# A change to a kernel

A Trainium2 kernel in Tile for eight cores. Each change is traced through the code before it is run; then its result is given, and at the end why.

## The inputs

From the reference program:

~~~python
kernel_name = 'mk_adj_preln_d2_adj_512_122af1'
def setup_float32(seed: int = 0):
    np.random.seed(seed)
    _w = jnp.asarray
    def _rec_inputs():
        import jax
        import jax.numpy as jnp
        _gk = jax.random.key(0)
        x = -0.0002928 + 1 * jax.random.normal(jax.random.fold_in(_gk, 1), (3327, 512), jnp.float32)
        _a = jax.random.bernoulli(jax.random.fold_in(_gk, 2), 0.00480914, (3327, 3327))
        _a = jnp.logical_or(_a, jnp.swapaxes(_a, -1, -2))
        _a = jnp.logical_or(_a, jnp.eye(3327, dtype=bool))
        _af = _a.astype(jnp.float32)
        _af = _af * jax.random.uniform(jax.random.fold_in(_gk, 3), (3327, 3327), jnp.float32, 0.05, 5.41998)
        adj = _af
        return x, adj
    x, adj = _rec_inputs()
    def _L0_gnn_setup():
        import jax, jax.numpy as jnp
        import numpy as np
        N = 8192
        D = 512
        key = jax.random.key(0)
        ks = jax.random.split(key, 6)
        s = 1.0 / np.sqrt(D)
        return {'x': jax.random.normal(ks[0], (N, D), jnp.float32), 'spatial_encoding': jax.random.normal(ks[1], (N, N), jnp.float32), 'edge_encoding': jax.random.normal(ks[2], (N, N), jnp.float32), 'Wq': jax.random.normal(ks[3], (D, D), jnp.float32) * s, 'bq': jnp.zeros((D,), jnp.float32), 'Wk': jax.random.normal(ks[4], (D, D), jnp.float32) * s, 'bk': jnp.zeros((D,), jnp.float32), 'Wv': jax.random.normal(ks[5], (D, D), jnp.float32) * s, 'bv': jnp.zeros((D,), jnp.float32)}
    _L0_gnn_all = _L0_gnn_setup()
    _L0_gnn_in = {k: v for k, v in _L0_gnn_all.items() if k in ('Wq', 'bq', 'Wk', 'bk', 'Wv', 'bv', )}
    del _L0_gnn_all
    def _L1_gnn_setup():
        import jax, jax.numpy as jnp
        import numpy as np
        N = 4096
        D_IN = 512
        D_OUT = 512
        key = jax.random.key(0)
        k1, k2, k3 = jax.random.split(key, 3)
        X = jax.random.normal(k1, (N, D_IN), dtype=jnp.float32)
        A = jax.random.uniform(k2, (N, N), dtype=jnp.float32)
        W = jax.random.normal(k3, (D_OUT, D_IN), dtype=jnp.float32) * (1.0 / np.sqrt(D_IN))
        return {'X': X, 'A': A, 'W': W}
    _L1_gnn_all = _L1_gnn_setup()
    _L1_gnn_in = {k: v for k, v in _L1_gnn_all.items() if k in ('W', )}
    del _L1_gnn_all
    return {
        "x": x,
        "adj": adj,
        "L0_gnn_Wq": _L0_gnn_in["Wq"],
        "L0_gnn_bq": _L0_gnn_in["bq"],
        "L0_gnn_Wk": _L0_gnn_in["Wk"],
        "L0_gnn_bk": _L0_gnn_in["bk"],
        "L0_gnn_Wv": _L0_gnn_in["Wv"],
        "L0_gnn_bv": _L0_gnn_in["bv"],
        "L1_gnn_W": _L1_gnn_in["W"],
    }
def setup_inputs():
    return {k: jnp.asarray(v).astype(jnp.bfloat16) for k, v in setup_float32(0).items()}
~~~

## The kernel

This version passes the check below.

~~~python
import concourse.bass as bass
from concourse import mybir
from concourse.masks import make_identity
BF = mybir.dt.bfloat16
F32 = mybir.dt.float32
AF = mybir.ActivationFunctionType
ALU = mybir.AluOpType
AX = mybir.AxisListType
P = 128
N = 3327
D = 512
KD = 4
NT = 26
MI = 416
EPS = 1e-5
GROUP = [list(range(8))]
ISZ = [128, 128, 128, 32]
IOF = [0, 128, 256, 384]
GA = [(0, 256), (256, 160)]
ZI = [[0, 1], [2, 3]]
def input_shard_spec():
    return {}
def jcol(n):
    if n < 24:
        return 128 * (3 * (n % 8) + n // 8)
    return 3072 if n == 24 else 3199
def kk(n):
    return 127 if n == 24 else 128
def kernel(tc, ins, outs):
    nc = tc.nc
    x, adj = ins["x"], ins["adj"]
    out = outs[0]
    scale = 1.0 / (float(D) ** 0.5)
    with (
        tc.sbuf_pool(name="big", bufs=1) as big,
        tc.sbuf_pool(name="cst", bufs=1) as cst,
        tc.sbuf_pool(name="wrk", bufs=2) as wrk,
        tc.psum_pool(name="ps", bufs=8) as ps,
        tc.manual_schedule(),
    ):
        def psum(shape, dt=F32):
            return ps.tile(shape, dt, tag="ps", name="pst")
        wq = cst.tile([P, KD, D], BF, name="wq", tag="W0")
        nc.sync.dma_start(out=wq[:], in_=ins["L0_gnn_Wq"][:, :].rearrange("(k p) d -> p k d", p=P))
        ident = cst.tile([P, P], BF, name="ident")
        make_identity(nc, ident[:])
        pid = nc.partition_id()
        xo = cst.tile([P, 4, D], BF, name="xo")
        nc.scalar.dma_start(out=xo[:, 0, :], in_=x[bass.ds(pid * 384, 128), :])
        nc.scalar.preload_act_table_set("natural_log_exp_and_others")
        wks = cst.tile([P, KD, 64], BF, name="wks")
        nc.sync.dma_start(out=wks[:], in_=ins["L0_gnn_Wk"][:, bass.ds(pid * 64, 64)].rearrange("(k p) d -> p k d", p=P))
        bq = cst.tile([P, KD], BF, name="bq")
        nc.sync.dma_start(out=bq[:], in_=ins["L0_gnn_bq"][:].rearrange("(k p) -> p k", p=P))
        nc.sync.dma_start(out=xo[:, 1:3, :], in_=x[bass.ds(pid * 384 + 128, 256), :].rearrange("(t p) d -> p t d", p=P))
        nc.sync.dma_start(out=xo[0:16, 3, :], in_=x[bass.ds(pid * 16 + 3072, 16), :])
        nc.sync.dma_start(out=xo[16:32, 3, :], in_=x[bass.ds(pid * 16 + 3199, 16), :])
        an = big.tile([P, 4, N], BF, name="an", tag="B")
        ccs = [(0, 768), (768, 768), (1536, 768), (2304, 1023)]
        def adjload(ci):
            c0, cw = ccs[ci]
            a = nc.sync.dma_start(
                out=an[:, 0:3, c0:c0 + cw],
                in_=adj[bass.ds(pid * 384, 384), c0:c0 + cw].rearrange("(t p) d -> p t d", p=P),
            )
            return a
        def adjload_rem():
            nc.sync.dma_start(out=an[0:16, 3, :], in_=adj[bass.ds(pid * 16 + 3072, 16), :])
            nc.sync.dma_start(out=an[16:32, 3, :], in_=adj[bass.ds(pid * 16 + 3199, 16), :])
        adjload(0)
        ones = cst.tile([P, 1], BF, name="ones")
        nc.vector.memset(ones[:], 1.0)
        epst = cst.tile([P, 1], F32, name="epst")
        nc.vector.memset(epst[:], EPS)
        class LN:
            def __init__(self, src, n, dst):
                self.src, self.n, self.dst = src, n, dst
                self.st = wrk.tile([P, 6], F32, name="st", bufs=4)
                self.mv = wrk.tile([P, 2], F32, name="mv", bufs=4)
                self.rs = wrk.tile([P, 1], F32, name="rs", bufs=4)
                self.nb = wrk.tile([P, 1], F32, name="nb", bufs=4)
            def S(self):
                n = self.n
                nc.vector.bn_stats(out=self.st[:n], in_=self.src)
                nc.vector.bn_aggr(out=self.mv[:n], in_=self.st[:n])
            def R(self):
                n = self.n
                nc.scalar.activation(out=self.rs[:n], in_=self.mv[:n, 1:2], func=AF.Ln, bias=epst[:n])
                nc.scalar.activation(out=self.rs[:n], in_=self.rs[:n], func=AF.Exp, scale=-0.5)
            def N(self):
                n = self.n
                nc.vector.scalar_tensor_tensor(out=self.nb[:n], in0=self.mv[:n, 0:1], scalar=-1.0, in1=self.rs[:n], op0=ALU.mult, op1=ALU.mult)
                nc.scalar.activation(out=self.dst, in_=self.src, func=AF.Relu, scale=self.rs[:n], bias=self.nb[:n])
        ho = cst.tile([P, 4, D], BF, name="ho", tag="HO")
        hto = cst.tile([P, 3, KD, P], BF, name="hto", tag="W3")
        htor = cst.tile([P, KD, 32], BF, name="htor")
        hts = [big.tile([P, 8, D], BF, name=f"ht{s}", tag=f"A{s}") for s in range(3)]
        has = [big.tile([P, 8, D], BF, name=f"ha{s}", tag=f"H{s}") for s in range(3)]
        hr = big.tile([P, 2, D], BF, name="hr", tag="R0")
        at = big.tile([P, NT, MI], BF, name="at")
        gs = cst.tile([P, KD, D], BF, name="gs", tag="GS")
        gown = cst.tile([P, 320], BF, name="gown")
        nc.gpsimd.memset(gown[:], 0.0)
        gall = big.tile([P, 8, 320], BF, name="gall", tag="W1")
        crow = cst.tile([1, D], BF, name="crow")
        cb = cst.tile([P, KD], F32, name="cb")
        qts = [cst.tile([P, KD, w], BF, name=f"qt{g}", tag=f"Q{g}") for g, (_, w) in enumerate(GA)]
        sst = big.tile([P, NT, MI], F32, name="sst", tag="C")
        hrt = big.tile([P, 2, KD, P], BF, name="hrt", tag="R1")
        htcopy = []
        def hT_own(t):
            n = ISZ[t]
            pt = psum([P, KD, P], BF)
            for k in range(KD):
                nc.tensor.transpose(pt[:, k, :n], ho[:n, t, k * P:(k + 1) * P], ident[:n, :n])
            dst = hto[:, t] if t < 3 else htor[:]
            htcopy.append(nc.vector.tensor_copy(out=dst, in_=pt[:, :, :n]))
        def G():
            pg = psum([P, KD, 64])
            for m in range(KD):
                for k in range(KD):
                    nc.tensor.matmul(pg[:, m, :], lhsT=wq[:, k, m * P:(m + 1) * P], rhs=wks[:, k, :], start=(k == 0), stop=(k == KD - 1))
            pc = psum([1, 64])
            for k in range(KD):
                nc.tensor.matmul(pc[:], lhsT=bq[:, k:k + 1], rhs=wks[:, k, :], start=(k == 0), stop=(k == KD - 1))
            return pg, pc
        def gcopy(pg, pc):
            nc.vector.tensor_copy(out=gown[:, 0:256], in_=pg[:].rearrange("p a b -> p (a b)"))
            nc.vector.tensor_copy(out=gown[0:1, 256:320], in_=pc[:])
        def Gin():
            nc.vector.tensor_copy(out=gs[:].rearrange("p k (r f) -> p k r f", r=8), in_=gall[:, :, 0:256].rearrange("p r (k f) -> p k r f", k=KD))
            nc.vector.tensor_copy(out=crow[:].rearrange("p (r f) -> p r f", r=8), in_=gall[0:1, :, 256:320])
        def cvec():
            pc = psum([P, KD])
            for m in range(KD):
                nc.tensor.matmul(pc[:, m:m + 1], lhsT=crow[:, m * P:(m + 1) * P], rhs=ones[0:1, :], start=True, stop=True)
            nc.vector.tensor_scalar(out=cb[:], in0=pc[:], scalar1=scale, scalar2=None, op0=ALU.mult)
        def qp(g, then=lambda: None):
            for m in range(KD):
                pq = psum([P, GA[g][1]])
                for k in range(KD):
                    w = gs[:, k, m * P:(m + 1) * P]
                    if g == 0:
                        nc.tensor.matmul(pq[:].rearrange("p (t i) -> p t i", t=2), lhsT=w, rhs=hto[:, 0:2, k, :], start=(k == 0), stop=(k == KD - 1))
                    else:
                        nc.tensor.matmul(pq[:, 0:P], lhsT=w, rhs=hto[:, 2, k, :], start=(k == 0), stop=(k == KD - 1))
                if g == 1:
                    for k in range(KD):
                        nc.tensor.matmul(pq[:, P:P + 32], lhsT=gs[:, k, m * P:(m + 1) * P], rhs=htor[:, k, :], start=(k == 0), stop=(k == KD - 1))
                if m == 0:
                    then()
                nc.scalar.activation(out=qts[g][:, m, :], in_=pq[:], func=AF.Identity, scale=scale, bias=cb[:, m:m + 1])
        def adjT(n, eng):
            pa = psum([P, 2, 384], BF)
            for u in range(2):
                c0 = jcol(n + u)
                for i in range(3):
                    nc.tensor.transpose(pa[:, u, IOF[i]:IOF[i] + P], an[:, i, c0:c0 + P], ident[:])
            if eng == "a":
                nc.scalar.copy(out=at[:, n:n + 2, 0:384], in_=pa[:])
            else:
                nc.vector.tensor_copy(out=at[:, n:n + 2, 0:384], in_=pa[:])
        def adjT_rem():
            pa = psum([P, NT, 32], BF)
            for n in range(NT):
                c0 = jcol(n)
                nc.tensor.transpose(pa[:, n, :], an[:32, 3, c0:c0 + P], ident[:32, :32])
            nc.vector.tensor_copy(out=at[:, :, 384:416], in_=pa[:])
        def hT(n, k):
            if n < 24:
                return hts[n // 8][:, n % 8, k * P:(k + 1) * P]
            return hrt[:, n - 24, k, :]
        mxs = [cst.tile([P, 2, 256], BF, name="mx0"), cst.tile([P, 3, 160], BF, name="mx1")]
        def scores(g, n0, cnt):
            g0, w = GA[g]
            pS = psum([P, cnt, w])
            for u in range(cnt):
                for k in range(KD):
                    nc.tensor.matmul(pS[:, u, :], lhsT=hT(n0 + u, k), rhs=qts[g][:, k, :], start=(k == 0), stop=(k == KD - 1))
            dst = sst[:, n0:n0 + cnt, g0:g0 + w]
            nc.vector.scalar_tensor_tensor(out=dst, in0=at[:, n0:n0 + cnt, g0:g0 + w], scalar=2.0, in1=pS[:], op0=ALU.mult, op1=ALU.add)
            cp = nc.gpsimd.tensor_copy if g else nc.scalar.copy
            if n0 == 0:
                cp(out=mxs[g][:], in_=dst)
            else:
                sb = wrk.tile([P, cnt, w], BF, name="sb", tag="sb", bufs=3)
                cp(out=sb[:], in_=dst)
                flush_max(g)
                pend[g].append((cnt, sb))
        pend = [[], []]
        def flush_max(g):
            while pend[g]:
                cnt, sb = pend[g].pop()
                nc.vector.tensor_tensor(out=mxs[g][:, :cnt], in0=mxs[g][:, :cnt], in1=sb[:], op=ALU.max)
        mcs = cst.tile([P, 4], BF, name="mcs")
        mbs = [cst.tile([P, 1, w], F32, name=f"mb{g}") for g, (_, w) in enumerate(GA)]
        def max_f(g):
            flush_max(g)
            m = mxs[g]
            nc.vector.tensor_tensor(out=m[:, 0, :], in0=m[:, 0, :], in1=m[:, 1, :], op=ALU.max)
            if g == 1:
                nc.vector.tensor_tensor(out=m[:, 0, :], in0=m[:, 0, :], in1=m[:, 2, :], op=ALU.max)
        def max_t(g):
            w = GA[g][1]
            m = mxs[g]
            pm = psum([P, 2, P], BF)
            for q, i in enumerate(ZI[g]):
                z = ISZ[i]
                nc.tensor.transpose(pm[:z, q, :], m[:, 0, q * P:q * P + z], ident[:])
            if g == 0:
                nc.vector.reduce_max(out=mcs[:, 0:2], in_=pm[:], axis=AX.X)
            else:
                nc.vector.reduce_max(out=mcs[:, 2:3], in_=pm[:, 0, :], axis=AX.X)
                nc.vector.reduce_max(out=mcs[:32, 3:4], in_=pm[:32, 1, :], axis=AX.X)
        def max_b(g):
            pb = psum([P, GA[g][1]])
            for q, i in enumerate(ZI[g]):
                z = ISZ[i]
                nc.tensor.matmul(pb[:, q * P:q * P + z], lhsT=mcs[:z, i:i + 1].to_broadcast([z, P]), rhs=ident[:z, :z], start=True, stop=True)
            nc.scalar.copy(out=mbs[g][:, 0, :], in_=pb[:])
        pT = big.tile([P, NT, MI], BF, name="pT", tag="B")
        def expo(g, n0, cnt, eng=nc.vector):
            g0, w = GA[g]
            dd = wrk.tile([P, 2, 256], F32, name="dd", tag="dd", bufs=3)
            dv = dd[:].rearrange("p a b -> p (a b)")[:, :cnt * w].rearrange("p (a b) -> p a b", a=cnt)
            eng.tensor_tensor(out=dv, in0=sst[:, n0:n0 + cnt, g0:g0 + w], in1=mbs[g][:].to_broadcast([P, cnt, w]), op=ALU.subtract)
            nc.scalar.activation(out=pT[:, n0:n0 + cnt, g0:g0 + w], in_=dv, func=AF.Exp)
        GB = [(n, min(3, NT - n)) for n in range(0, NT, 3)]
        with tc.collective(replica_groups=GROUP, sems=8, shared_outs=[gall[:]] + [h[:] for h in hts] + [h[:] for h in has] + [hr[:]]) as cc:
            pw = psum([P, P])
            def warm(c):
                for _ in range(c):
                    nc.tensor.matmul(pw[:], lhsT=ident[:], rhs=ident[:], start=True, stop=True)
            warm(32)
            cc_inc = {}
            def send_hT(t):
                cc_inc["t", t] = cc.remote_dma_broadcast_einops(hts[t][:], hto[:, t].rearrange("p k i -> p (k i)"), remote_sem=cc.sems[t], repeat="R p f -> S p R f")
            L = [LN(xo[:ISZ[t], t, :], ISZ[t], ho[:ISZ[t], t, :]) for t in range(4)]
            L[0].S()
            L[0].R()
            L[0].N()
            gcopy(*G())
            gi = cc.remote_dma_broadcast_einops(gall[:], gown[:], remote_sem=cc.sems[7], repeat="R p f -> S p R f")
            L[1].S()
            L[1].R()
            warm(8)
            hT_own(0)
            send_hT(0)
            def after(ci, i):
                tc.add_manual_dep(adjload(ci).ins, i.ins.name, mybir.DependencyInfo(mybir.DependencyClass.Sync, mybir.DependencyReason.DATA), reason="behind a send")
            after(1, htcopy[0])
            after(2, htcopy[0])
            L[1].N()
            L[2].S()
            L[2].R()
            L[2].N()
            warm(16)
            hT_own(1)
            send_hT(1)
            after(3, htcopy[1])
            cc.wait_inc(cc.sems[7], gi, acquire=[gall[:]])
            Gin()
            adjload_rem()
            L[3].S()
            L[3].R()
            L[3].N()
            adjT(0, "v")
            hT_own(2)
            send_hT(2)
            adjT(8, "a")
            adjT(16, "v")
            hT_own(3)
            warm(8)
            ra = cc.remote_dma_broadcast_einops(hr[:, 0, :], ho[0:16, 3, :], remote_sem=cc.sems[6], repeat="R p f -> S (R p) f")
            rb = cc.remote_dma_broadcast_einops(hr[:, 1, :], ho[16:32, 3, :], remote_sem=cc.sems[6], repeat="R p f -> S (R p) f")
            hi = [cc.remote_dma_broadcast_einops(has[s][:], ho[:, s, :], remote_sem=cc.sems[3 + s], repeat="R p f -> S p R f") for s in range(3)]
            for s in range(3):
                cc.wait_inc(cc.sems[s], cc_inc["t", s], acquire=[hts[s][:]])
            cc.wait_inc(cc.sems[6], ra + rb, acquire=[hr[:]])
            for s in range(3):
                cc.wait_inc(cc.sems[3 + s], hi[s], acquire=[has[s][:]])
        qp(0, cvec)
        scores(0, 0, 2)
        for s in range(3):
            adjT(8 * s + 2, "va"[s % 2])
        for s in range(3):
            adjT(8 * s + 4, "va"[s % 2])
        scores(0, 2, 2)
        qp(1)
        for s in range(3):
            adjT(8 * s + 6, "va"[s % 2])
        scores(0, 4, 2)
        adjT(24, "a")
        for n in range(6, 24, 2):
            if n == 20:
                for u in range(2):
                    pt = psum([P, KD, P], BF)
                    for k in range(KD):
                        nc.tensor.transpose(pt[:, k, :], hr[:, u, k * P:(k + 1) * P], ident[:])
                    nc.vector.tensor_copy(out=hrt[:, u], in_=pt[:])
            scores(0, n, 2)
        scores(0, 24, 2)
        adjT_rem()
        wown = cst.tile([P, D], BF, name="wown", tag="U1")
        nc.sync.dma_start(out=wown[0:64, :], in_=ins["L0_gnn_Wv"][bass.ds(pid * 64, 64), :])
        nc.sync.dma_start(out=wown[64:128, :], in_=ins["L1_gnn_W"][bass.ds(pid * 64, 64), :])
        wto = cst.tile([P, D], BF, name="wto", tag="U0")
        wta = cst.tile([P, 8, D], BF, name="wta", tag="GS")
        bv = cst.tile([P, D], BF, name="bv")
        nc.sync.dma_start(out=bv[:], in_=ins["L0_gnn_bv"][:].partition_broadcast(P))
        dg = cst.tile([P, 4, P], BF, name="dg")
        nc.gpsimd.memset(dg[:], 0.0)
        for t in range(3):
            nc.sync.dma_start(out=dg[:, t, :], in_=adj[bass.ds(pid * 384 + 128 * t, 128), bass.ds(pid * 384 + 128 * t, 128)])
        nc.sync.dma_start(out=dg[0:16, 3, 0:16], in_=adj[bass.ds(pid * 16 + 3072, 16), bass.ds(pid * 16 + 3072, 16)])
        nc.sync.dma_start(out=dg[16:32, 3, 16:32], in_=adj[bass.ds(pid * 16 + 3199, 16), bass.ds(pid * 16 + 3199, 16)])
        def wtrans():
            pw = psum([P, KD, P], BF)
            for k in range(KD):
                nc.tensor.transpose(pw[:, k, :], wown[:, k * P:(k + 1) * P], ident[:])
            nc.scalar.copy(out=wto[:], in_=pw[:].rearrange("p a b -> p (a b)"))
        def wT(which, k):
            return wta[:, :, k * P + which * 64:k * P + which * 64 + 64]
        for q, (n, c) in enumerate(GB):
            if q == 7:
                wtrans()
            scores(1, n, c)
            if q == 1:
                max_f(0)
            if q == 2:
                max_t(0)
            if q == 3:
                max_b(0)
            if q >= 4:
                expo(0, 2 * (q - 4), 2)
        xb = cst.tile([P, 4, D], F32, name="xb")
        x1 = xb
        h1o = cst.tile([P, 4, D], BF, name="h1o", tag="W1")
        rz = cst.tile([P, 4], F32, name="rz")
        h1s = [big.tile([P, 8, D], BF, name=f"h1{s}", tag=f"A{s}") for s in range(3)]
        h1r = big.tile([P, 2, D], BF, name="h1r", tag="R1")
        uts = [cst.tile([P, KD, w], BF, name=f"ut{g}", tag=f"U{g}") for g, (_, w) in enumerate(GA)]
        def rowtile(main, rem, n):
            if n < 24:
                return main[n // 8][:, n % 8, :]
            return rem[:, n - 24, :]
        def prod(acc, main, rem, rhs, g, n, last):
            g0, w = GA[g]
            k_ = kk(n)
            r = rowtile(main, rem, n)
            for d in range(KD):
                nc.tensor.matmul(acc[d][:], lhsT=r[:k_, d * P:(d + 1) * P], rhs=rhs[:k_, n, g0:g0 + w], start=(n == 0), stop=last and n == NT - 1)
        def evac(acc, dst):
            for d in range(KD):
                if d % 2:
                    nc.vector.tensor_copy(out=dst[:, d, :], in_=acc[d][:])
                else:
                    nc.scalar.copy(out=dst[:, d, :], in_=acc[d][:])
        def zsum(g):
            pz = psum([P, 2])
            for q, i in enumerate(ZI[g]):
                z = ISZ[i]
                for n in range(NT):
                    k_ = kk(n)
                    nc.tensor.matmul(pz[:z, q:q + 1], lhsT=pT[:k_, n, IOF[i]:IOF[i] + z], rhs=ones[:k_], start=(n == 0), stop=(n == NT - 1))
            for q, i in enumerate(ZI[g]):
                z = ISZ[i]
                nc.vector.reciprocal(out=rz[:z, i:i + 1], in_=pz[:z, q:q + 1])
        def outproj(g, i):
            z = ISZ[i]
            o = IOF[i] - GA[g][0]
            po = psum([P, D])
            for d in range(KD):
                nc.tensor.matmul(po[:z], lhsT=uts[g][:, d, o:o + z], rhs=wT(0, d), start=(d == 0), stop=(d == KD - 1))
            nc.vector.scalar_tensor_tensor(out=x1[:z, i, :], in0=po[:z], scalar=rz[:z, i:i + 1], in1=xb[:z, i, :], op0=ALU.mult, op1=ALU.add)
            l = LN(x1[:z, i, :], z, h1o[:z, i, :])
            l.S()
            l.R()
            return l
        with tc.collective(replica_groups=GROUP, sems=5, shared_outs=[wta[:]] + [h[:] for h in h1s] + [h1r[:]]) as cc:
            def send(dst, src, t):
                return cc.remote_dma_broadcast_einops(dst, src, remote_sem=cc.sems[t], repeat="R p f -> S p R f")
            def sendr(dst, src):
                a = cc.remote_dma_broadcast_einops(dst[:, 0, :], src[0:16, 3, :], remote_sem=cc.sems[3], repeat="R p f -> S (R p) f")
                b = cc.remote_dma_broadcast_einops(dst[:, 1, :], src[16:32, 3, :], remote_sem=cc.sems[3], repeat="R p f -> S (R p) f")
                return a + b
            acc = [psum([P, 256]) for _ in range(KD)]
            wi = send(wta[:], wto[:], 4)
            cc.wait_inc(cc.sems[4], wi, acquire=[wta[:]])
            jobs = [lambda n=n: expo(0, n, 2, nc.gpsimd if n in (12, 18, 24) else nc.vector) for n in range(10, NT, 2)]
            for q, (n, c) in enumerate(GB):
                jobs.append(lambda n=n, c=c, q=q: expo(1, n, c, nc.gpsimd if q % 3 == 2 else nc.vector))
            for n in range(NT):
                if n == 2:
                    max_f(1)
                if n == 7:
                    max_t(1)
                if n == 10:
                    max_b(1)
                if jobs and (n % 2 == 0 or n > 12):
                    jobs.pop(0)()
                prod(acc, has, hr, pT, 0, n, True)
            evac(acc, uts[0])
            for j in jobs:
                j()
            for i in range(4):
                z = ISZ[i]
                nc.gpsimd.tensor_tensor(out=xb[:z, i, :], in0=xo[:z, i, :], in1=bv[:z], op=ALU.add)
            acc = [psum([P, 160]) for _ in range(KD)]
            for n in range(NT):
                if n == 6:
                    zsum(0)
                if n == 8:
                    l0 = outproj(0, 0)
                    l1 = outproj(0, 1)
                    l0.N()
                    e0 = send(h1s[0][:], h1o[:, 0, :], 0)
                    l1.N()
                    e1 = send(h1s[1][:], h1o[:, 1, :], 1)
                prod(acc, has, hr, pT, 1, n, True)
            evac(acc, uts[1])
            zsum(1)
            l2 = outproj(1, 2)
            l3 = outproj(1, 3)
            l2.N()
            e2 = send(h1s[2][:], h1o[:, 2, :], 2)
            l3.N()
            e3 = sendr(h1r, h1o)
            for s, e in enumerate((e0, e1, e2)):
                cc.wait_inc(cc.sems[s], e, acquire=[h1s[s][:]])
            cc.wait_inc(cc.sems[3], e3, acquire=[h1r[:]])
        dj = cst.tile([P, 4], F32, name="dj")
        dm = wrk.tile([P, 4, P], F32, name="dm", tag="dd", bufs=3)
        nc.vector.tensor_tensor(out=dm[:], in0=dg[:], in1=ident[:].unsqueeze(1).to_broadcast([P, 4, P]), op=ALU.mult)
        nc.vector.reduce_sum(out=dj[:], in_=dm[:], axis=AX.X)
        dsc = cst.tile([P, 4], F32, name="dsc")
        nc.scalar.activation(out=dsc[:], in_=dj[:], func=AF.Ln, bias=1.0)
        nc.scalar.activation(out=dsc[:], in_=dsc[:], func=AF.Exp, scale=-0.5)
        zts = [cst.tile([P, KD, w], BF, name=f"zt{g}", tag=f"Q{g}") for g, (_, w) in enumerate(GA)]
        tpo = cst.tile([P, 4, D], BF, name="tpo", tag="W0")
        tpa = big.tile([P, 3, 8, D], BF, name="tpa", tag="C")
        tps = [tpa[:, s] for s in range(3)]
        tpr = big.tile([P, 2, D], BF, name="tpr", tag="R0")
        def own(acc, g):
            for q, i in enumerate(ZI[g]):
                for d in range(KD):
                    z = ISZ[i]
                    o = IOF[i] - GA[g][0]
                    nc.tensor.matmul(acc[d][:, o:o + z], lhsT=h1o[:z, i, d * P:(d + 1) * P], rhs=ident[:z, :z], start=False, stop=(q == 1))
        def temp(g, i):
            z = ISZ[i]
            o = IOF[i] - GA[g][0]
            po = psum([P, D])
            for d in range(KD):
                nc.tensor.matmul(po[:z], lhsT=zts[g][:, d, o:o + z], rhs=wT(1, d), start=(d == 0), stop=(d == KD - 1))
            nc.scalar.activation(out=tpo[:z, i, :], in_=po[:z], func=AF.Copy, scale=dsc[:z, i:i + 1])
        oo = cst.tile([P, 4, D], BF, name="oo", tag="HO")
        identf = cst.tile([P, P], F32, name="identf")
        make_identity(nc, identf[:])
        def finish(i, src, c0=0, cw=D):
            z = ISZ[i]
            rl = wrk.tile([P, D], F32, name="rl", tag="dd", bufs=3)
            nc.scalar.activation(out=rl[:z, :cw], in_=src, func=AF.Relu, scale=dsc[:z, i:i + 1])
            nc.vector.tensor_tensor(out=oo[:z, i, c0:c0 + cw], in0=rl[:z, :cw], in1=x1[:z, i, c0:c0 + cw], op=ALU.add)
        def second(acc, i, n, c0=0, cw=D):
            k_ = kk(n)
            nc.tensor.matmul(acc[:], lhsT=at[:k_, n, IOF[i]:IOF[i] + P], rhs=rowtile(tps, tpr, n)[:k_, c0:c0 + cw], start=(n == 0), stop=False)
        def second_own(acc, i, c0=0, cw=D):
            nc.tensor.matmul(acc[:], lhsT=ident[:], rhs=tpo[:, i, c0:c0 + cw], start=False, stop=True)
        with tc.collective(replica_groups=GROUP, sems=4, shared_outs=[tpa[:], tpr[:]]) as cc:
            acc = [psum([P, 256]) for _ in range(KD)]
            for n in range(NT):
                prod(acc, h1s, h1r, at, 0, n, False)
            own(acc, 0)
            evac(acc, zts[0])
            acc = [psum([P, 160]) for _ in range(KD)]
            for n in range(NT):
                if n == 4:
                    temp(0, 0)
                    e0 = send(tps[0], tpo[:, 0, :], 0)
                    temp(0, 1)
                    e1 = send(tps[1], tpo[:, 1, :], 1)
                prod(acc, h1s, h1r, at, 1, n, False)
            own(acc, 1)
            evac(acc, zts[1])
            cc.wait_inc(cc.sems[0], e0, acquire=[tps[0]])
            a0 = psum([P, D])
            for n in range(8):
                second(a0, 0, n)
            temp(1, 2)
            e2 = send(tps[2], tpo[:, 2, :], 2)
            temp(1, 3)
            e3 = sendr(tpr, tpo)
            cc.wait_inc(cc.sems[1], e1, acquire=[tps[1]])
            cc.wait_inc(cc.sems[2], e2, acquire=[tps[2]])
            cc.wait_inc(cc.sems[3], e3, acquire=[tpr[:]])
        oa = [big.tile([P, 8, D], BF, name=f"oa{s}", tag=f"H{s}") for s in range(2)]
        ob = [big.tile([P, 8, 256], BF, name=f"ob{s}", tag=f"A{s}") for s in range(2)]
        orr = big.tile([P, 2, D], BF, name="orr", tag="R1")
        ov = out[0:3072, :].rearrange("(r t p) d -> t p r d", t=3, p=P)
        with tc.collective(replica_groups=GROUP, sems=5, shared_outs=[o[:] for o in oa] + [o[:] for o in ob] + [orr[:]]) as cc:
            a1 = psum([P, D])
            for n in range(8, 16):
                second(a0, 0, n)
            for n in range(16):
                second(a1, 1, n)
            for n in range(16, NT):
                second(a0, 0, n)
            second_own(a0, 0)
            finish(0, a0[:])
            f0 = send(oa[0][:], oo[:, 0, :], 0)
            for n in range(16, NT):
                second(a1, 1, n)
            second_own(a1, 1)
            finish(1, a1[:])
            f1 = send(oa[1][:], oo[:, 1, :], 1)
            pr = psum([P, KD, 32])
            for d in range(KD):
                for n in range(NT):
                    k_ = kk(n)
                    nc.tensor.matmul(pr[:, d, :], lhsT=rowtile(tps, tpr, n)[:k_, d * P:(d + 1) * P], rhs=at[:k_, n, 384:416], start=(n == 0), stop=False)
                nc.tensor.matmul(pr[:, d, :], lhsT=tpo[:32, 3, d * P:(d + 1) * P], rhs=ident[:32, :32], start=False, stop=True)
            rT = cst.tile([P, KD, 32], F32, name="rT")
            nc.vector.tensor_copy(out=rT[:], in_=pr[:])
            c0 = psum([P, 256])
            for n in range(NT):
                second(c0, 2, n, 0, 256)
                if n == 8:
                    pq = psum([P, D])
                    for d in range(KD):
                        nc.tensor.transpose(pq[:32, d * P:(d + 1) * P], rT[:, d, :], identf[:])
                    finish(3, pq[:32])
                    f3 = sendr(orr, oo)
            second_own(c0, 2, 0, 256)
            finish(2, c0[:], 0, 256)
            f2 = send(ob[0][:], oo[:, 2, 0:256], 2)
            c1 = psum([P, 256])
            for n in range(NT):
                second(c1, 2, n, 256, 256)
            second_own(c1, 2, 256, 256)
            finish(2, c1[:], 256, 256)
            f4 = send(ob[1][:], oo[:, 2, 256:512], 4)
            cc.wait_inc(cc.sems[0], f0, acquire=[oa[0][:]])
            cc.wait_inc(cc.sems[1], f1, acquire=[oa[1][:]])
            cc.wait_inc(cc.sems[3], f3, acquire=[orr[:]])
            cc.wait_inc(cc.sems[2], f2, acquire=[ob[0][:]])
            cc.wait_inc(cc.sems[4], f4, acquire=[ob[1][:]])
            nc.sync.dma_start(out=ov[0], in_=oa[0][:])
            nc.sync.dma_start(out=ov[1], in_=oa[1][:])
            nc.sync.dma_start(out=out[3072:3200, :], in_=orr[:, 0, :])
            nc.sync.dma_start(out=out[3200:3327, :], in_=orr[1:128, 1, :])
            nc.sync.dma_start(out=ov[2][:, :, 0:256], in_=ob[0][:])
            nc.sync.dma_start(out=ov[2][:, :, 256:512], in_=ob[1][:])
~~~

## The check

Each version is built for the chip and then run in the instruction-level simulator with its race detector on. The run must end, and the outputs must be finite and agree with the reference within bounds. A version can fail by a data race, a semaphore race, a deadlock, NaN or inf, wrong values, a read of memory that it has not written, or a refusal by the build. The simulator fills memory that was never written with NaN and refuses most reads of bytes that still belong to an earlier tile. Tile gives a tile its slot at its first write; tiles of one tag take their slots in the order in which the code first writes them, while other ready work may be reordered; a deadlock over slots is found when the kernel is built.

## Change 1, to the kernel above

~~~diff
--- before.py
+++ after.py
@@ -65,8 +65,9 @@
             )
             return a
         def adjload_rem():
-            nc.sync.dma_start(out=an[0:16, 3, :], in_=adj[bass.ds(pid * 16 + 3072, 16), :])
+            a = nc.sync.dma_start(out=an[0:16, 3, :], in_=adj[bass.ds(pid * 16 + 3072, 16), :])
             nc.sync.dma_start(out=an[16:32, 3, :], in_=adj[bass.ds(pid * 16 + 3199, 16), :])
+            return a
         adjload(0)
         ones = cst.tile([P, 1], BF, name="ones")
         nc.vector.memset(ones[:], 1.0)
@@ -129,6 +130,7 @@
             nc.vector.tensor_copy(out=gown[0:1, 256:320], in_=pc[:])
         def Gin():
             nc.vector.tensor_copy(out=gs[:].rearrange("p k (r f) -> p k r f", r=8), in_=gall[:, :, 0:256].rearrange("p r (k f) -> p k r f", k=KD))
+        def Cin():
             nc.vector.tensor_copy(out=crow[:].rearrange("p (r f) -> p r f", r=8), in_=gall[0:1, :, 256:320])
         def cvec():
             pc = psum([P, KD])
@@ -150,16 +152,20 @@
                 if m == 0:
                     then()
                 nc.scalar.activation(out=qts[g][:, m, :], in_=pq[:], func=AF.Identity, scale=scale, bias=cb[:, m:m + 1])
-        def adjT(n, eng):
+        def adjT(n, eng, defer=False):
             pa = psum([P, 2, 384], BF)
             for u in range(2):
                 c0 = jcol(n + u)
                 for i in range(3):
                     nc.tensor.transpose(pa[:, u, IOF[i]:IOF[i] + P], an[:, i, c0:c0 + P], ident[:])
-            if eng == "a":
-                nc.scalar.copy(out=at[:, n:n + 2, 0:384], in_=pa[:])
-            else:
-                nc.vector.tensor_copy(out=at[:, n:n + 2, 0:384], in_=pa[:])
+            def copy():
+                if eng == "a":
+                    nc.scalar.copy(out=at[:, n:n + 2, 0:384], in_=pa[:])
+                else:
+                    nc.vector.tensor_copy(out=at[:, n:n + 2, 0:384], in_=pa[:])
+            if defer:
+                return copy
+            copy()
         def adjT_rem():
             pa = psum([P, NT, 32], BF)
             for n in range(NT):
@@ -246,10 +252,10 @@
             warm(8)
             hT_own(0)
             send_hT(0)
-            def after(ci, i):
-                tc.add_manual_dep(adjload(ci).ins, i.ins.name, mybir.DependencyInfo(mybir.DependencyClass.Sync, mybir.DependencyReason.DATA), reason="behind a send")
-            after(1, htcopy[0])
-            after(2, htcopy[0])
+            def after(i, *dmas):
+                for d in dmas:
+                    tc.add_manual_dep(d.ins, i.ins.name, mybir.DependencyInfo(mybir.DependencyClass.Sync, mybir.DependencyReason.DATA), reason="behind a send")
+            after(htcopy[0], adjload(1), adjload(2), adjload(3))
             L[1].N()
             L[2].S()
             L[2].R()
@@ -257,30 +263,32 @@
             warm(16)
             hT_own(1)
             send_hT(1)
-            after(3, htcopy[1])
             cc.wait_inc(cc.sems[7], gi, acquire=[gall[:]])
             Gin()
-            adjload_rem()
+            c0 = adjT(0, "v", True)
+            adjT(8, "a")
+            c16 = adjT(16, "v", True)
+            hT_own(2)
+            send_hT(2)
+            Cin()
+            c0()
+            c16()
+            after(htcopy[2], adjload_rem())
+            qp(0, cvec)
             L[3].S()
             L[3].R()
             L[3].N()
-            adjT(0, "v")
-            hT_own(2)
-            send_hT(2)
-            adjT(8, "a")
-            adjT(16, "v")
+            cc.wait_inc(cc.sems[0], cc_inc["t", 0], acquire=[hts[0][:]])
+            scores(0, 0, 2)
             hT_own(3)
-            warm(8)
             ra = cc.remote_dma_broadcast_einops(hr[:, 0, :], ho[0:16, 3, :], remote_sem=cc.sems[6], repeat="R p f -> S (R p) f")
             rb = cc.remote_dma_broadcast_einops(hr[:, 1, :], ho[16:32, 3, :], remote_sem=cc.sems[6], repeat="R p f -> S (R p) f")
             hi = [cc.remote_dma_broadcast_einops(has[s][:], ho[:, s, :], remote_sem=cc.sems[3 + s], repeat="R p f -> S p R f") for s in range(3)]
-            for s in range(3):
+            for s in range(1, 3):
                 cc.wait_inc(cc.sems[s], cc_inc["t", s], acquire=[hts[s][:]])
             cc.wait_inc(cc.sems[6], ra + rb, acquire=[hr[:]])
             for s in range(3):
                 cc.wait_inc(cc.sems[3 + s], hi[s], acquire=[has[s][:]])
-        qp(0, cvec)
-        scores(0, 0, 2)
         for s in range(3):
             adjT(8 * s + 2, "va"[s % 2])
         for s in range(3):
~~~

### Trace

1. The diff, hunk by hunk.
- `adjload_rem` returns its first DMA (rows 0:16 of `an[:, 3, :]`); the second, rows 16:32, is not returned.
- `Gin` is split: `gs` stays, the `crow` copy moves to `Cin`.
- `adjT` gains `defer`, returning a closure that copies `pa` to `at[:, n:n+2, 0:384]`.
- `after` takes an instruction and several DMAs; chunks 1, 2 and 3 all follow `htcopy[0]`.
- The first collective block is reordered: `adjT(0/8/16)` before `hT_own(2)`, then `Cin`, the two copies, `adjload_rem` behind `htcopy[2]`, `qp(0, cvec)`, `L[3]`, a wait on `sems[0]`, `scores(0, 0, 2)`, `hT_own(3)`, the sends, the remaining waits. One `warm(8)` goes.

2. `gs` and `crow`. `cc.wait_inc(cc.sems[7], gi, acquire=[gall[:]])` precedes `Gin()` and `Cin()`. `Gin` writes all of `gs`: 8 blocks of 64 columns for each of 4 k. `Cin` writes `crow`, 8 × 64 = 512 columns. Are they written before their first reads? `qp(0, cvec)` comes after both; its m=0 matmuls read `gs`, then `cvec` reads `crow` and writes all four columns of `cb`, then the activation reads `cb`. Producers precede readers throughout. `ones` was set at the start. Closed.

3. PSUM slots: tag `ps`, 8 slots, each one bank. `pw` holds one slot from its first warm matmul to its last.
In the new order, after `hT_own(1)` come pa0 (2 × 384 × 2 = 1536 bytes), pa8, pa16, then pt for `hT_own(2)`.
Can the deferred copies deadlock? Before the copies of pa0 and pa16 stand only pa8's ScalarE copy and pt's VectorE copy. Live at worst: pw, pa0, pa8, pa16, pt, five of eight, plus earlier tiles whose readers are already queued ahead. The last warm call is `warm(16)`, before `hT_own(1)`, so pw is then releasable. pa0's release depends on `c0()`, which needs only the transposes. Next `qp` takes pq(m=0), pc, pq(1..3), and each is evacuated in turn. No cycle.

4. The name `c0` in `kernel`. `c0 = adjT(0, "v", True)` binds `c0` in `kernel`'s scope, where `c0 = psum([P, 256])` already binds it later. Could a nested function pick up the wrong one? `adjload` unpacks its own `c0, cw`; `adjT` and `adjT_rem` assign a local `c0`; `finish`, `second` and `second_own` take it as a parameter. Called as `c0()`, it is still the closure. The closure's `n`, `eng`, `pa` are fixed per call. `copy` inside `adjT` reads `eng="v"` and takes VectorE.

5. Adjacency chunks. `adjT(0)` needs `jcol(0)=0` and `jcol(1)=384`, columns 0 to 511, chunk 0. `adjT(8)` needs `jcol(8)=128`, `jcol(9)=512`, up to 639, chunk 0. `adjT(16)` needs 256 and 640, up to 767, chunk 0 exactly. So the three early transposes need none of the delayed chunks. `adjT(2)` reads 768 and 1152, chunk 1, issued earlier in code and tracked.
The manual edge direction: `add_manual_dep(d.ins, i.ins.name, ...)` keeps the form used before the change, with the DMA waiting on the copy. `htcopy[0]` precedes chunks 1 to 3 in code; `htcopy[2]` exists when `adjload_rem()` is evaluated, since `hT_own(2)` has run: the list holds t = 0, 1, 2.

6. Sync queue under `manual_schedule`. Could a DMA held on the queue block something its copy needs? Chunks 1 to 3 wait for `htcopy[0]`, which needs `ho[:,0]`, from `xo[:,0]` on the scalar queue, plus `ident`. Nothing behind them on sync feeds that. The remainder DMA waits on `htcopy[2]`, which needs `ho[:,2]`, from `xo[:,1:3]`, loaded earlier on sync. L[3] reads `xo[:32,3]`, loaded before chunk 0. The second remainder DMA has no manual edge, but shares no bytes with the first (partitions 16:32), and its reader `adjT_rem` is tracked by the tile. Closed.

7. L[3] and the own transposes. `ho[:,3]` rows 0:32 are written by `L[3].N()` before `hT_own(3)` transposes them into `htor`. `qp(0)` uses `gs` and `hto[:, 0:2]`, both copied already; `htor` is read only by `qp(1)`, later. `wrk` stat tiles have bufs=4 for four LNs. Closed.

8. Semaphores and a cross-core cycle. `sems[0]` receives the broadcasts of `send_hT(0)`; the increment `cc_inc["t", 0]` is waited once, now earlier, and the later loop runs s = 1, 2, so no wait is lost or doubled.
Does the early wait stop a core from sending something another needs? All cores issue `send_hT(0)` before any wait. The wait at `sems[7]` precedes it too, and `gi` is sent first. Waits run sems 7, 0, 1, 2, 6, 3..5; what each needs is sent earlier in the program on every core. Sends of `ra`, `rb`, `hi` come after the `sems[0]` wait, whose cause is a prior send. No cycle.

9. `scores(0, 0, 2)` inside the collective. It reads `hT(0, k)` and `hT(1, k)`: `hts[0][:, 0..1]`, acquired just above. It reads `qts[0]`, all four m, and `at[:, 0:2, 0:256]`, written by `c0()`. Its product goes to `sst` (tag C, first use) and `mxs[0]`, whole, by `nc.scalar.copy`. `pend` and `flush_max` are defined before the block, though `scores` does not reach them at n0=0. PSUM: 2 × 256 × 4 = 2048 bytes, one bank. In that bank, u=0's group closes before u=1's `start` clears bits, so the finished columns keep their data.
`hts[0]` as shared out: remote writes land before the wait; the local reads follow `acquire`. No later send in the block targets `hts[0]`. Does local compute on another shared output matter? It touches none.

10. `hi` reads `ho[:, s, :]` for s 0..2 and `ra`, `rb` rows 0:32 of slot 3: all written. Removing `warm(8)` drops only `pw` writes.

11. Weighing. The riskiest new access is the read of `hts[0]` in `scores(0, 0, 2)` while the collective is open; it is closed by `cc.wait_inc(cc.sems[0], cc_inc["t", 0], acquire=[hts[0][:]])`. The deferred PSUM copies are closed by the five-slot count. A residual risk is the builder's treatment of an acquire followed by further sends in one block, though `gall` on `sems[7]` already has that shape. The forecast is a pass.

Verdict before the run: it passes the check (chance of passing: 85 in 100).

### Result

The version passed the check.

## Why change 1 passed

A near version failed with a data race:

~~~text
concourse.bass_interp.WorkerRaceCondition: Worker process crashed during simulation: 1 (exit code 1), 2 (exit code 1), 3 (exit code 1), 4 (exit code 1), 5 (exit code 1), 6 (exit code 1), 7 (exit code 1), 8 (exit code 1)
Worker 1 raised bass_rust.RaceCondition: Multi-core race on ht0_141: prior op issued by core 0, current op issued by core 0 (detected on core 0)
READ(ht0_141) without proper synchronization with prior op WRITE(ht0_141) that updates collective_0_88 to 14, but this READ only waited on collective_0_88 >= 0.
[cut]
~~~

From that version to this one:

~~~diff
--- before.py
+++ after.py
@@ -279,4 +279,5 @@
             L[3].R()
             L[3].N()
+            cc.wait_inc(cc.sems[0], cc_inc["t", 0], acquire=[hts[0][:]])
             scores(0, 0, 2)
             hT_own(3)
@@ -284,5 +285,5 @@
             rb = cc.remote_dma_broadcast_einops(hr[:, 1, :], ho[16:32, 3, :], remote_sem=cc.sems[6], repeat="R p f -> S (R p) f")
             hi = [cc.remote_dma_broadcast_einops(has[s][:], ho[:, s, :], remote_sem=cc.sems[3 + s], repeat="R p f -> S p R f") for s in range(3)]
-            for s in range(3):
+            for s in range(1, 3):
                 cc.wait_inc(cc.sems[s], cc_inc["t", s], acquire=[hts[s][:]])
             cc.wait_inc(cc.sems[6], ra + rb, acquire=[hr[:]])
~~~

The place most likely to break is the moved `scores(0, 0, 2)`. It reads `hts[0][:, 0..1]`, part of the buffer that the `send_hT(0)` broadcasts of all eight cores fill (the message's WRITE is core 0's own), and it now stands before the loop that used to announce those counts. `cc.wait_inc(cc.sems[0], cc_inc["t", 0], acquire=[hts[0][:]])`, printed just above it, keeps it right. By default the call executes nothing; of the reads and writes of `hts[0]` on this core, it makes only the later ones wait for the count. A reader that precedes it in the code therefore gets no wait.

The near version differs in exactly that: the announcement for slot 0 stayed in `for s in range(3)`, after the scores. Its message shows the result: a READ of `ht0_141` against a WRITE that brings `collective_0_88` to 14, while the READ "only waited on collective_0_88 >= 0". The reading instruction is not named, but it must be a matmul of `scores(0, 0, 2)`, the only reader of `hts[0]` between the two places of the wait.

The other risks close in the code. Chunk 0 holds columns 0 to 767, all that `adjT(0)`, `adjT(8)` and `adjT(16)` need. `gs`, `crow` and `cb` are written before `qp(0, cvec)` uses them. The deferred PSUM copies wait only on transposes already issued.

On a chip. No chip run of this version is shown, and a pass in the simulator leaves that open.

The trace in hindsight. The forecast was right. Steps 8 and 9 decided it: the slot-0 wait precedes the read and the loop keeps slots 1 and 2. Step 8 is false where it treats waits as a running sequence: "Waits run sems 7, 0, 1, 2, 6, 3..5" gives only their order in the code, and that the later sends "come after the `sems[0]` wait" is true of the code's order alone. By default `wait_inc` executes nothing and does not hold the sends; it makes later accesses to the acquired buffers wait. The conclusion of no cycle stands. If "it" in "The wait at `sems[7]` precedes it too" means `send_hT(0)`, that is false as well: this `wait_inc` stands after `send_hT(0)` and `send_hT(1)`. Step 9's "remote writes land before the wait" is loose in the same way: they land before the reads that wait. Step 3 is false in "stand only pa8's ScalarE copy and pt's VectorE copy": `Cin()`'s VectorE copy of `crow` also stands before `c0()`; it needs only `gall`, which `Gin()` has already waited for on the same engine, so no deadlock follows. Step 11's "residual risk", an acquire followed by further sends, is settled for the checker by the pass. Recounts hold: 1536 bytes for pa0, 2048 for the scores tile, 767 as chunk 0's last column, five live PSUM tiles.

To carry over. When a reader of a buffer filled by peers is moved earlier inside a collective, check that the `wait_inc` whose `acquire` names that buffer stands before the reader in the code, since the declaration covers only later accesses.
